# A change to a kernel

A Trainium2 kernel in Tile for eight cores. Each change is traced through the code before it is run; then its result is given, and at the end why.

## The inputs

From the reference program:

~~~python
kernel_name = 'mk_xattn_seq_d2_seqx_r4_04096b'
~~~

The reference program's inputs, by name, type and shape, before any split over the cores:

~~~text
x: bfloat16 [32, 112, 320]
ctx_2048: bfloat16 [32, 375, 512]
fside_S_0: bfloat16 [112]
L0_xattn_Wq: bfloat16 [320, 320]
L0_xattn_Wk: bfloat16 [320, 512]
L0_xattn_Wv: bfloat16 [320, 512]
L0_xattn_Wk_ip: bfloat16 [320, 512]
L0_xattn_Wv_ip: bfloat16 [320, 512]
L0_xattn_Wo: bfloat16 [320, 320]
L0_xattn_bo: bfloat16 [320]
L1_xattn_W_q: bfloat16 [320, 320]
L1_xattn_W_k: bfloat16 [512, 320]
L1_xattn_W_v: bfloat16 [512, 320]
L1_xattn_W_k_ip: bfloat16 [512, 320]
L1_xattn_W_v_ip: bfloat16 [512, 320]
L1_xattn_W_out: bfloat16 [320, 320]
L1_xattn_b_out: bfloat16 [320]
~~~

## The kernel

This version passes the check below. Parts that the changes do not touch are left out, as marked.

~~~python
import ml_dtypes
import numpy as np
from concourse import mybir
import concourse.bass as bass
F32 = mybir.dt.float32
BF = mybir.dt.bfloat16
AF = mybir.ActivationFunctionType
ALU = mybir.AluOpType
AX = mybir.AxisListType
I32 = mybir.dt.int32
SH = ("core_a", "core_b", "hbm")
NB, S, C, T, E, H = 4, 112, 320, 375, 512, 20
TXT0, TXT1 = 77, 371
KP = 400
OFF = (0, 128, 192)
ROWS0 = (128, 128, 119)
# ... lines 17 to 22 stand in the diff
def _tables():
    p = np.arange(128)
    k = p % 32
    ident = np.eye(128)
    bones = (p[:, None] // 16 == p[None, :] // 16)
    b4 = ((k >= 16) & (k < 20)) * 1.0
    def strip(cols):
        t = np.zeros((128, 72))
        for c, v in cols.items():
            t[:, c] = v
        return t
    mt = (p < 77) * 1.0
    ss = [strip({31: mt, 32: 1 - mt}), strip({32: 1.0}), strip({31: 1.0, 39: 1.0}), strip({31: 1.0}), strip({31: b4})]
# ... lines 36 to 38 left out
    s0 = sel(lambda r, c, g: r == 2 * g + c // 16)
    s1 = sel(lambda r, c, g: ((r == g) & (c < 16)) | ((r == 8 + g) & (c >= 16) & (c < 20)))
    s4 = sel(lambda r, c, g: (r == g) & (c >= 16) & (c < 20))
    tb = np.concatenate([bones, ident] + ss + [s0, s1, s4], 1).astype(np.float32).astype(ml_dtypes.bfloat16)
    mA = (p // 16 % 2 == 0) * 1.0
    fl = np.where((k >= 8) & (k < 13), 1e-12, 1.0)
    tf = np.stack([mA, 1 - mA, mt, 1 - mt, 0.25 * b4, b4, fl], 1)
    return np.ascontiguousarray(tb), np.ascontiguousarray(tf.astype(np.float32))
def kernel(tc, ins, outs):
# ... lines 48 to 55 left out
    def pool(name, bufs=1, psum=False):
# ... lines 57 to 62 left out
    wk = pool("wk", 2)
    vp = pool("vp", 2)
    pp = pool("pp", 16)
    kp0 = pool("kp0", 2)
    prp = pool("prp", 6)
    psc = pool("psc", 1, True)
    pacc = pool("pacc", 1, True)
    pgen = pool("pgen", 4, True)
    def ct(shape, dt, name):
        return cst.tile(shape, dt, name=name)
    tb = ct([128, tb_np.shape[1]], BF, "tb")
    tf = ct([128, tf_np.shape[1]], F32, "tf")
    bones, ident = tb[:, 0:128], tb[:, 128:256]
    def strip(i, first):
        o = 256 + 72 * i + 31 - first
        return tb[:, o:o + 32]
# ... lines 79 to 91 left out
    ctxT = ct([128, 4, 1536], BF, "ctxT")
# ... lines 93 to 99 left out
    e0, e1, e2, e3 = [pair_tile(f"e{i}") for i in range(4)]
# ... lines 101 to 105 left out
    xT = sqT("xT", xf, 448)
    WqT = sqT("WqT", ins["L0_xattn_Wq"], C)
    WviT = wT(e1[:, 0], ins["L0_xattn_Wv_ip"])
    WvT = wT(e1[:, 1], ins["L0_xattn_Wv"])
# ... lines 110 to 121 left out
    Wki1 = wload(e2[:, 0], ins["L1_xattn_W_k_ip"])
    Wk1 = wload(e2[:, 1], ins["L1_xattn_W_k"])
    Wv1 = wload(e3[:, 0], ins["L1_xattn_W_v"])
    Wvi1 = wload(e3[:, 1], ins["L1_xattn_W_v_ip"])
    Wq1 = ct([128, 3, C], BF, "Wq1")
    nc.sync.dma_start(out=Wq1[:, 0:2, :], in_=ins["L1_xattn_W_q"][0:256, :].rearrange("(k p) c -> p k c", p=128))
    nc.sync.dma_start(out=Wq1[:, 2, :], in_=ins["L1_xattn_W_q"][192:320, :])
    Wout = ct([128, 5, C], BF, "Wout")
# ... lines 130 to 134 left out
    bout = ct([1, C], BF, "bout")
    nc.sync.dma_start(out=bout[:], in_=ins["L1_xattn_b_out"][:].unsqueeze(0))
    mbc = ct([128, S], BF, "mbc")
    nc.sync.dma_start(out=mbc[:], in_=ins["fside_S_0"][:].unsqueeze(0).broadcast_to([128, S]))
    KT1 = ct([128, 3, NB, KP], BF, "KT1")
    nc.gpsimd.memset(KT1[:, :, :, T:KP], 0.0)
    V1 = ct([128, NB, 3, H, 32], BF, "V1")
    nc.gpsimd.memset(V1[:, :, :, :, 20:32], 0.0)
    U = ct([128, NB, 3, T + 1], BF, "U")
    xTb = ct([128, 3, 448], BF, "xTb")
    x1T = ct([128, 3, 448], BF, "x1T")
    WoT = ct([128, 5, C], BF, "WoT")
    q2 = [ct([128, 3, NB, 2, S], BF, f"q2_{l}") for l in range(2)]
    thr = [ct([128, NB, 3], F32, f"thr{l}") for l in range(2)]
    qmx = [ct([128, NB, 3], F32, f"qmx{l}") for l in range(2)]
    res = ct([S, NB, C], BF, "res")
    def gen():
        return pgen.tile([128, 512], F32, name="gen")
    cnt = [0]
    def evac(o, i, eng=None):
        if eng is None:
            cnt[0] += 1
            eng = "a" if cnt[0] % 2 else "v"
        if eng == "a":
            nc.scalar.activation(o, i, AF.Copy)
        else:
            nc.vector.tensor_copy(o, i)
    def kproj(dst, W, b, t0, t1, mc):
        g = gen()
        n = t1 - t0
        for kc in range(4):
            nc.tensor.matmul(g[:, 0:n], W[:, kc, OFF[mc]:OFF[mc] + 128], ctxT[:, kc, b * T + t0:b * T + t1],
                             start=kc == 0, stop=kc == 3)
        nc.vector.tensor_copy(dst[:, mc, t0:t1], g[:, 0:n])
    def kproj0(dst, b, mc):
        g = gen()
        for t0, t1, W in ((0, TXT0, WkT), (TXT0, T, WkiT)):
            for kc in range(4):
                nc.tensor.matmul(g[:, t0:t1], W[:, kc, OFF[mc]:OFF[mc] + 128], ctxT[:, kc, b * T + t0:b * T + t1],
                                 start=kc == 0, stop=kc == 3)
        nc.vector.tensor_copy(dst[:, mc, 0:T], g[:, 0:T])
    def vproj(W, b, tk):
        g = gen()
        for kc in range(4):
# ... lines 179 to 196 stand in the diff
                lo = 64 if kc == 2 else 0
                nc.tensor.matmul(g[:, mc * S:(mc + 1) * S], W[lo:128, kc, OFF[mc]:OFF[mc] + 128],
                                 src[lo:128, kc, b * S:(b + 1) * S], start=kc == 0, stop=kc == 2)
        gq = g[:, 0:3 * S]
        sq = wk.tile([128, 3 * S], BF, name="sq")
        nc.scalar.activation(sq[:], gq, AF.Square)
# ... lines 203 to 213 stand in the diff
    G_R = (0, 2, 0, 2, 2)
    GO = (0, 2, 1, 3, 4)
    class Scores:
        def __init__(self, l):
            self.l = l
        def pair(self, b, blks, K):
            ps = psc.tile([128, 2, 512], F32, name="ps")
            p = pp.tile([128, 2, 2, 224], BF, name="p")
            n = len(blks)
            for s, (g, tk) in enumerate(blks):
                mc, r0 = G_MC[g], G_R[g]
                for r in range(2):
                    lo = 32 * (r0 + r)
                    nc.tensor.matmul(ps[:, r, s * 224:(s + 1) * 224],
                                     K[lo:lo + 32, mc, tk * 128:(tk + 1) * 128],
                                     q2[self.l][lo:lo + 32, mc, b, :, :], start=True, stop=True)
            src = ps[:, :, 0:224 * n].rearrange("p r (s q) -> p s r q", s=n)
            if self.l:
                nc.scalar.activation(p[:, 0:n], src, AF.Exp, scale=0.25, bias=mC1[:])
            else:
                nc.scalar.activation(p[:, 0:n], src, AF.Exp, scale=0.25)
            return [(k, (p, s)) for s, k in enumerate(blks)]
    mC1 = ct([128, 1], F32, "mC1")
    nc.gpsimd.memset(mC1[:], -C1)
    def pv(acc, c0, blocks, rows, stat, first=None, **kw):
        for tk in range(3):
            p, s = blocks[tk]
            n = rows[tk]
            for j in range(4):
                st = tk == 0 if first is None else (first and tk == 0)
                nc.tensor.matmul(acc[32 * j:32 * j + 32, c0:c0 + S], stat(tk, j)[0:n],
                                 p[0:n, s, j // 2, (j % 2) * S:(j % 2 + 1) * S], start=st, stop=tk == 2,
                                 tile_position=(0, 32 * j), skip_group_check=first is not None)
    def spread(i, F, g, o):
# ... lines 248 to 260 stand in the diff
        t = wk.tile(shp, F32, name=name + "t")
        nc.vector.tensor_scalar(y[:].bitcast(I32), x.bitcast(I32), 1, None, ALU.arith_shift_right)
        nc.vector.tensor_scalar(y[:].bitcast(I32), y[:].bitcast(I32), -1, 0x5F3759DF, ALU.mult, ALU.add)
        for o in (y[:], out):
            nc.vector.scalar_tensor_tensor(t[:], x, -0.5, y[:], ALU.mult, ALU.mult)
            nc.vector.tensor_tensor(t[:], t[:], y[:], ALU.mult)
            nc.vector.scalar_tensor_tensor(o, t[:], 1.5, y[:], ALU.add, ALU.mult)
    wo_e = shr.tile([128, 3, H, 2, 16], BF, name="wo_e", tag="big")
    nc.gpsimd.memset(wo_n[64:128, 2, :], 0.0)
    for cc in range(3):
# ... lines 271 to 339 stand in the diff
            for cc in range(3):
                n = 64 if cc == 2 else 128
                nc.tensor.transpose(t[:, cc * 128:cc * 128 + n], wo_e[0:n, cc, 4 * g:4 * g + 4].rearrange("p h u d -> p (h u d)"),
                                    ident[0:n, 0:n])
            evac(WoT[:, g, :], t[:, 0:C])
# ... lines 345 to 350 stand in the diff
        nc.vector.tensor_tensor(sqS[:], ipc, ipc, ALU.mult)
        gn = gen()
        for kc in range(4):
            nc.tensor.matmul(gn[:, 0:16], ones128[:], sqS[:, kc].rearrange("p b t -> p (b t)"), start=kc == 0, stop=kc == 3)
        nm = wk.tile([128, 16], F32, name="nm")
        nc.vector.tensor_scalar(nm[:], gn[:, 0:16], 1e-24, None, ALU.max)
        nr = wk.tile([128, 16], F32, name="nr")
# ... lines 358 to 379 stand in the diff
            n = T - k * 128
            for kc in range(4):
                nc.tensor.matmul(g[:, 0:n], ctxT[:, kc, a:a + 128], ctxT[:, kc, a:a + n], start=kc == 0, stop=kc == 3)
            m = min(128, n)
            nc.vector.tensor_copy(U[:, b, k, k * 128:k * 128 + m], g[:, 0:m])
            if n > 128:
# ... lines 386 to 523 stand in the diff
    def flags():
        fl = wk.tile([128, 2, NB, 3], F32, name="fl")
        for l in range(2):
            nc.vector.tensor_tensor(fl[:, l], qmx[l][:], thr[l][:], ALU.is_gt)
        fr = wk.tile([128, 1], F32, name="fr")
        nc.vector.tensor_reduce(fr[:], fl[:].rearrange("p l b m -> p (l b m)"), AX.X, ALU.max)
        fb = wk.tile([128, 1], BF, name="fb")
        nc.vector.tensor_copy(fb[:], fr[:])
        g = gen()
        nc.tensor.matmul(g[0:1, 0:128], fb[:], ident, start=True, stop=True)
        nc.vector.tensor_reduce(fr[0:1], g[0:1, 0:128], AX.X, ALU.max)
        nc.vector.tensor_copy(myf[:], fr[0:1].broadcast_to([1, 16]))
    def flags_send():
        with tc.collective(replica_groups=[list(range(8))], shared_outs=[allf[:]], sems=1) as cc:
            (recv,) = cc.sems
            cc.remote_dma_broadcast_einops(allf[:], myf[:], remote_sem=recv, repeat="R p f -> S p R f")
            cc.wait_inc(recv, 16, acquire=[allf[:]])
# ... lines 541 to 571 stand in the diff
            (recv,) = cc.sems
            cc.remote_dma_broadcast_einops(every[b][:], src[:, b, :], remote_sem=recv, repeat="R p f -> S p R f")
            cc.wait_inc(recv, 16, acquire=[every[b][:]])
        nc.sync.dma_start(out=out[:, :, :].rearrange("(r b) s c -> b s r c", b=NB)[b], in_=every[b][:])
    flags_send()
    for b in range(NB):
        send(res, b)
    for cm in reversed(pools[2:]):
        cm.__exit__(None, None, None)
    flag = nc.values_load(flag_i[0:1, 0:1], min_val=0, max_val=1)
    with tc.If(flag > 0):
        exact_path(tc, ins, send, tb_d, tf_d)
    for cm in reversed(pools[:2]):
        cm.__exit__(None, None, None)
def exact_path(tc, ins, send, tb_d, tf_d):
    nc = tc.nc
    pools = []
    def pool(name, bufs=1, psum=False):
        cm = tc.psum_pool(name=name, bufs=bufs) if psum else tc.sbuf_pool(name=name, bufs=bufs)
        pools.append(cm)
        return cm.__enter__()
    cst = pool("x_cst")
    wk = pool("x_wk", 2)
    ps = pool("x_ps", 2, True)
    def ct(shape, name, dt=BF):
        return cst.tile(shape, dt, name="x_" + name)
    def wt(shape, name, dt=BF):
        return wk.tile(shape, dt, name="x_" + name)
    def bank(name="x_g", dt=F32):
        return ps.tile([128, 512], F32, name=name) if dt == F32 else ps.tile([128, 1024], BF, name=name)
    ident = ct([128, 128], "ident")
# ... lines 603 to 638 left out
    res = ct([S, NB, C], "res")
# ... lines 640 to 668 left out
        ob = wt([128, 1, C], "ob")
# ... lines 670 to 682 left out
        xT = transposed(wt([128, 3, S], "xT"), xn, S, C)
# ... lines 684 to 696 left out
        x1 = wt([128, 1, C], "x1")
        finish_layer(o[0:S, 0:C], W0["o"], bias[0], xn[0:S, 0, :], x1[0:S, 0, :])
        xT = transposed(wt([128, 3, S], "xT"), x1, S, C)
        V = natural(W1["v"], cT, 0, TXT1, "va")
# ... lines 701 to 703 left out
        sq = wt([S, E], "sq", F32)
# ... lines 705 to 751 left out
~~~

## The check

Each version is built for the chip and then run in the instruction-level simulator with its race detector on. The run must end, and the outputs must be finite and agree with the reference within bounds. A version can fail by a data race, a semaphore race, a deadlock, NaN or inf, wrong values, a read of memory that it has not written, or a refusal by the build. The simulator fills memory that was never written with NaN and refuses most reads of bytes that still belong to an earlier tile. Tile gives a tile its slot at its first write; tiles of one tag take their slots in the order in which the code first writes them, while other ready work may be reordered; a deadlock over slots is found when the kernel is built. The race detector takes semaphore waits and drains, with what follows from them, as order. Queue order serves between TensorE's matmuls and transposes, except in the row-tile case below; on another engine it does not order a compute instruction's write after an earlier compute instruction's read, whatever the distance. It also counts as data races, when nothing orders them, two engines on one PSUM bank and 32-partition quadrant, reads included; two matmuls from different row tiles of one tiling mode into one bank and quadrant; and two Pool instructions in which different Q7 cores both read or both write the same 16 partitions, the cores being counted from each operand's start partition. A wait on an engine's compute instruction covers its earlier compute instructions. Most reads of SBUF or PSUM bytes last written under another tensor's name are refused, padding included.

## Change 1, to the kernel above

~~~diff
--- before.py
+++ after.py
@@ -17,6 +17,11 @@
 ROWS1 = (128, 128, 115)
 LIM0 = (4.0 * 60.0) ** 2
 LIM1 = (4.0 * 37.0) ** 2
+RK0, RX, RV0, RWO, RL1 = 4000.0, 7000.0, 10000.0, 14000.0, 22000.0
+RC = (5000.0, 12000.0, 16000.0, 20000.0)
+DUE0 = (11000.0, 28000.0, 62000.0, 96000.0)
+DUE1 = (42000.0, 76000.0, 110000.0, 130000.0)
+SLACK = 60.0
 C1 = 6.0
 def input_shard_spec():
     return {"x": (SH, None, None), "ctx_2048": (SH, None, None)}
@@ -179,18 +184,19 @@
             a = b * T + tk * 128
             nc.tensor.matmul(g[:, 0:C], ctxT[:, kc, a:a + 128], W[:, kc, :], start=kc == 0, stop=kc == 3)
         return g[:, 0:C].rearrange("p (h d) -> p h d", h=H)
-    def limits(l, b, K):
+    def lim_a(l, b, K):
         m = wk.tile([128, 3], F32, name="mabs")
         nc.vector.tensor_reduce(m[:], K[:, :, 0:T], AX.X, ALU.max, apply_absolute_value=True)
         m2 = wk.tile([128, 4], BF, name="m2")
         nc.vector.tensor_tensor(m2[:, 0:3], m[:], m[:], ALU.mult)
+        return m2
+    def lim_b(l, b, m2):
         g = gen()
         nc.tensor.matmul(g[:, 0:3], bones, m2[:, 0:3], start=True, stop=True)
         r = thr[l][:, b, :]
         nc.vector.tensor_scalar(r, g[:, 0:3], (1.0 / LIM0, 1.0 / LIM1)[l], 1e-20, ALU.mult, ALU.add)
         nc.vector.reciprocal(r, r)
-        return r
-    def qproj(l, b, W, src, lim):
+    def q_a(l, b, W, src):
         g = gen()
         for mc in range(3):
             for kc in range(3):
@@ -203,11 +209,13 @@
         qs = wk.tile([128, 3, 2, S], BF, name="qs")
         for e in range(2):
             nc.scalar.activation(qs[:, :, e, :], gq.rearrange("p (m s) -> p m s", m=3), AF.Copy, scale=tf[:, e:e + 1])
+        return sq, qs
+    def q_b(l, b, sq, qs):
         qn = gen()
         nc.tensor.matmul(qn[:, 0:3 * S], bones, sq[:], start=True, stop=True)
         qv = qn[:, 0:3 * S].rearrange("p (m s) -> p m s", m=3)
         gt = wk.tile([128, 3, S], BF, name="gt")
-        nc.vector.tensor_tensor(gt[:], qv, lim.unsqueeze(2).broadcast_to([128, 3, S]), ALU.is_le)
+        nc.vector.tensor_tensor(gt[:], qv, thr[l][:, b, :].unsqueeze(2).broadcast_to([128, 3, S]), ALU.is_le)
         nc.vector.tensor_tensor(q2[l][:, :, b], qs[:], gt[:].unsqueeze(2).broadcast_to([128, 3, 2, S]), ALU.mult)
         nc.vector.tensor_reduce(qmx[l][:, b, :], qv, AX.X, ALU.max)
     G_MC = (0, 0, 1, 1, 2)
@@ -248,13 +256,12 @@
         for j in range(4):
             nc.tensor.matmul(o[32 * j:32 * j + 32], selm(i, g)[32 * j:32 * j + 32], F[32 * j:32 * j + 32, :],
                              start=True, stop=True, tile_position=(32 * j, 32 * j))
-    def spread_mul(i, F, dst, other, dt=None):
-        for g0, g1 in ((0, 4), (4, 5)):
-            n = (g1 - g0) * S
-            gx = gen()
-            for g in range(g0, g1):
-                spread(i, F, g, gx[:, (g - g0) * S:(g - g0 + 1) * S])
-            nc.vector.tensor_tensor(dst[:, g0:g1, :], gx[:, 0:n].rearrange("p (g s) -> p g s", s=S), other[:, g0:g1, :], ALU.mult)
+    def spread_mul(i, F, dst, other, g0, g1):
+        n = (g1 - g0) * S
+        gx = gen()
+        for g in range(g0, g1):
+            spread(i, F, g, gx[:, (g - g0) * S:(g - g0 + 1) * S])
+        nc.vector.tensor_tensor(dst[:, g0:g1, :], gx[:, 0:n].rearrange("p (g s) -> p g s", s=S), other[:, g0:g1, :], ALU.mult)
     def rsqrt(x, out, name):
         shp = list(x.shape)
         y = wk.tile(shp, F32, name=name + "y")
@@ -271,69 +278,101 @@
         nc.gpsimd.tensor_copy(wo_e[:, cc], wo_n[:, cc].rearrange("p (h d) -> p h d", h=H).unsqueeze(2).broadcast_to([128, H, 2, 16]))
     for i in range(3):
         nc.gpsimd.tensor_scalar(xTb[:, i, :], xT[:, i, :], bo[:, i:i + 1], None, ALU.add)
+    A_, D_, P_ = "act", "dve", "pool"
+    class Step:
+        def __init__(self, f, pe, posts, deps, due, gen=0, ps=0, take=(), give=()):
+            self.f, self.pe, self.posts, self.deps, self.due = f, pe, posts, list(deps), due
+            self.use = [("gen", gen), ("ps", ps)]
+            self.take, self.give = take, give
+            self.done = None
+    steps = []
+    def add(f, pe, posts=(), deps=(), due=0.0, **kw):
+        st = Step(f, pe, list(posts), deps, due, **kw)
+        steps.append(st)
+        return st
+    def at(t):
+        st = Step(None, 0, [], [], 0)
+        st.done = t
+        return st
     SEQ = [(0, 0), (0, 1), (0, 2), (2, 0), (2, 1), (2, 2), (1, 0), (1, 1), (1, 2), (3, 0), (3, 1), (3, 2),
            (4, 0), (4, 1), (4, 2)]
-    class L0:
-        def __init__(self, b):
-            self.b = b
-        def proj(self):
-            b = self.b
-            def k(mc):
-                if mc == 0:
-                    self.K = kp0.tile([128, 3, KP], BF, name="KT0")
-                    nc.gpsimd.memset(self.K[:, :, T:KP], 0.0)
-                kproj0(self.K, b, mc)
-            def q():
-                qproj(0, b, WqT, xT, limits(0, b, self.K))
-            def v(i):
-                if i == 0:
-                    self.V = vp.tile([128, 3, H, 32], BF, name="V0")
-                    nc.gpsimd.memset(self.V[:, 1:3, :, 0:16], 0.0)
-                    nc.vector.tensor_scalar(self.V[:, 0, :, 0:16], vproj(WvT, b, 0), tf[:, 2:3], None, ALU.mult)
-                elif i == 1:
-                    nc.scalar.activation(self.V[:, 0, :, 16:32], vproj(WviT, b, 0), AF.Copy, scale=tf[:, 3:4])
-                else:
-                    nc.scalar.activation(self.V[:, i - 1, :, 16:32], vproj(WviT, b, i - 1), AF.Copy)
-            return [lambda i=i: k(i) for i in range(3)] + [q] + [lambda i=i: v(i) for i in range(4)]
-        def steps(self):
-            b = self.b
-            d = {}
-            def s(i):
-                d.update(sc0.pair(b, SEQ[2 * i:2 * i + 2], self.K))
-            def v(i):
-                if i == 0:
-                    self.A = pacc.tile([128, 512], F32, name="accA")
-                    self.B = pacc.tile([128, 512], F32, name="accB")
-                    self.pvs = wk.tile([128, 5, S], BF, name="pvs")
-                g = GO[i]
-                blk = [d[g, tk] for tk in range(3)]
-                pv(self.B, S, blk, ROWS0, lambda tk, j: strip(0 if tk == 0 else 1, 2 * i), first=i == 0)
-                if i == 4:
-                    pv(self.B, 0, blk, ROWS0, lambda tk, j: self.V[:, tk, 4 * g + j, :], first=False)
-                else:
-                    pv(self.A, i * S, blk, ROWS0, lambda tk, j: self.V[:, tk, 4 * g + j, :])
-            def e1():
-                self.F = wk.tile([128, S], BF, name="F")
-                zc = wk.tile([128, S], F32, name="zc")
-                nc.vector.tensor_scalar(zc[:], self.B[:, S:2 * S], 1e-30, None, ALU.max)
-                nc.scalar.activation(self.pvs[:, 0:4, :], self.A[:, 0:4 * S].rearrange("p (g s) -> p g s", s=S), AF.Copy)
-                nc.scalar.activation(self.pvs[:, 4, :], self.B[:, 0:S], AF.Copy)
-                nc.vector.reciprocal(zc[:], zc[:])
-                nc.vector.tensor_copy(self.F[:], zc[:])
-            def e2():
-                self.o0 = wk.tile([128, 5, S], BF, name="o0")
-                spread_mul(0, self.F, self.o0, self.pvs)
-            def e3():
-                gx = gen()
-                for cc in range(3):
-                    for i in range(5):
-                        nc.tensor.matmul(gx[:, cc * S:(cc + 1) * S], WoT[:, GO[i], OFF[cc]:OFF[cc] + 128], self.o0[:, i, :],
-                                         start=i == 0, stop=i == 4)
-                nc.vector.tensor_tensor(x1T[:, :, b * S:(b + 1) * S], gx[:, 0:3 * S].rearrange("p (c s) -> p c s", c=3),
-                                        xTb[:, :, b * S:(b + 1) * S], ALU.add)
-            sl = [lambda i=i: s(i) for i in range(8)]
-            vl = [lambda i=i: v(i) for i in range(5)]
-            return sl, vl, [e1, e2, e3]
+    def score_of(i):
+        return sorted({k // 2 for k in range(3 * i, 3 * i + 3)})
+    RDY = {"k0": at(RK0), "x": at(RX), "v0": at(RV0), "wo": at(RWO), "l1": at(RL1), "ctx": [at(t) for t in RC]}
+    def proj0(b, due, st):
+        c = [RDY["ctx"][b]]
+        def k(mc):
+            if mc == 0:
+                st["K"] = kp0.tile([128, 3, KP], BF, name="KT0")
+                nc.gpsimd.memset(st["K"][:, :, T:KP], 0.0)
+            kproj0(st["K"], b, mc)
+        def v(i):
+            if i == 0:
+                st["V"] = vp.tile([128, 3, H, 32], BF, name="V0")
+                nc.gpsimd.memset(st["V"][:], 0.0)
+                nc.scalar.activation(st["V"][:, 0, :, 0:16], vproj(WvT, b, 0), AF.Copy, scale=tf[:, 2:3])
+            elif i == 1:
+                nc.scalar.activation(st["V"][:, 0, :, 16:32], vproj(WviT, b, 0), AF.Copy, scale=tf[:, 3:4])
+            else:
+                nc.scalar.activation(st["V"][:, i - 1, :, 16:32], vproj(WviT, b, i - 1), AF.Copy)
+        prev = []
+        ks = []
+        for mc in range(3):
+            ks.append(add(lambda mc=mc: k(mc), 780, [(D_, 480)], c + [RDY["k0"]] + ks[:1], due - 6000 + 100 * mc, gen=1, take=("kp0",) if mc == 0 else ()))
+        la = add(lambda: st.update(m2=lim_a(0, b, st["K"])), 0, [(D_, 1300), (D_, 150)], ks, due - 4500)
+        lb = add(lambda: lim_b(0, b, st["m2"]), 60, [(D_, 130), (D_, 150)], [la], due - 2500, gen=1)
+        qa = add(lambda: st.update(zip(("sq", "qs"), q_a(0, b, WqT, xT))), 550, [(A_, 340), (A_, 430), (A_, 430)], [RDY["x"]], due - 4600, gen=1)
+        st["q"] = add(lambda: q_b(0, b, st["sq"], st["qs"]), 180, [(D_, 440), (D_, 440), (D_, 420)], [lb, qa], due - 2000, gen=1)
+        st["k"] = ks
+        st["v"] = []
+        for i in range(4):
+            st["v"].append(add(lambda i=i: v(i), 660, [(A_, 420)], c + [RDY["v0"]] + st["v"][:1], due - 1500 + 1000 * i, gen=1, take=("vp",) if i == 0 else ()))
+    def att0(b, due, st, prev):
+        d = {}
+        q, V = st["q"], st["v"]
+        def s(i):
+            d.update(sc0.pair(b, SEQ[2 * i:2 * i + 2], st["K"]))
+        def v(i):
+            if i == 0:
+                st["A"] = pacc.tile([128, 512], F32, name="accA")
+                st["B"] = pacc.tile([128, 512], F32, name="accB")
+                st["pvs"] = wk.tile([128, 5, S], BF, name="pvs")
+            g = GO[i]
+            blk = [d[g, tk] for tk in range(3)]
+            pv(st["B"], S, blk, ROWS0, lambda tk, j: strip(0 if tk == 0 else 1, 2 * i), first=i == 0)
+            if i == 4:
+                pv(st["B"], 0, blk, ROWS0, lambda tk, j: st["V"][:, tk, 4 * g + j, :], first=False)
+            else:
+                pv(st["A"], i * S, blk, ROWS0, lambda tk, j: st["V"][:, tk, 4 * g + j, :])
+        def e1():
+            st["F"] = wk.tile([128, S], BF, name="F")
+            zc = wk.tile([128, S], F32, name="zc")
+            nc.vector.tensor_scalar(zc[:], st["B"][:, S:2 * S], 1e-30, None, ALU.max)
+            nc.scalar.activation(st["pvs"][:, 0:4, :], st["A"][:, 0:4 * S].rearrange("p (g s) -> p g s", s=S), AF.Copy)
+            nc.scalar.activation(st["pvs"][:, 4, :], st["B"][:, 0:S], AF.Copy)
+            nc.vector.reciprocal(zc[:], zc[:])
+            nc.vector.tensor_copy(st["F"][:], zc[:])
+            st["o0"] = wk.tile([128, 5, S], BF, name="o0")
+        def e3():
+            gx = gen()
+            for cc in range(3):
+                for i in range(5):
+                    nc.tensor.matmul(gx[:, cc * S:(cc + 1) * S], WoT[:, GO[i], OFF[cc]:OFF[cc] + 128], st["o0"][:, i, :],
+                                     start=i == 0, stop=i == 4)
+            nc.vector.tensor_tensor(x1T[:, :, b * S:(b + 1) * S], gx[:, 0:3 * S].rearrange("p (c s) -> p c s", c=3),
+                                    xTb[:, :, b * S:(b + 1) * S], ALU.add)
+        S_, V_ = [], []
+        for i in range(8):
+            S_.append(add(lambda i=i: s(i), 250, [(A_, 830 if i < 7 else 480)], [q], due + 1200 * i, ps=1, take=("pp",),
+                          give=("kp0",) if i == 7 else ()))
+        for i in range(5):
+            V_.append(add(lambda i=i: v(i), 380, [], [S_[k] for k in score_of(i)] + V + V_[-1:], due + 3600 * i * 0.667 + 3000,
+                          take=("acc",) if i == 0 else (), give=("vp",) + ("pp",) * 8 if i == 4 else ()))
+        e = due + 14000
+        f1 = add(e1, 0, [(A_, 430), (A_, 170), (D_, 200), (D_, 900), (D_, 250)], [V_[4]], e, give=("acc",))
+        f2 = [add(lambda g0=g0, g1=g1: spread_mul(0, st["F"], st["o0"], st["pvs"], g0, g1), 80 * (g1 - g0), [(D_, 130 * (g1 - g0))], [f1], e + 1500, gen=1)
+              for g0, g1 in ((0, 4), (4, 5))]
+        st["x1"] = add(e3, 950, [(D_, 450)], f2 + [wo_step], e + 2000, gen=1)
     def wo_prep():
         for g in range(5):
             t = pgen.tile([128, 1024], BF, name="gen")
@@ -345,6 +384,11 @@
     ctxS = ct([128, 4, NB, 4, 32], BF, "ctxS")
     Vip = ct([128, NB, C + 16], BF, "Vip")
     rn = ct([128, 2, NB * 4], F32, "rn")
+    ones128 = ct([128, 128], BF, "ones128")
+    nc.gpsimd.memset(ones128[:], 1.0)
+    one_row = ct([1, S], BF, "one_row")
+    nc.gpsimd.memset(one_row[:], 1.0)
+    sc0, sc1 = Scores(0), Scores(1)
     def rn_prep():
         sqS = wk.tile([128, 4, NB, 4], BF, name="sqS")
         ipc = ctxT[:, :, 0:1500].rearrange("p k (b t) -> p k b t", b=NB)[:, :, :, TXT1:T]
@@ -358,22 +402,27 @@
         rsqrt(nm[:], nr[:], "nm")
         for i in range(2):
             nc.vector.tensor_scalar(rn[:, i], nr[:], (0.25, 0.5)[i], None, ALU.mult)
-    def ip_prep():
+    def ctxS_prep():
         nc.gpsimd.memset(ctxS[:], 0.0)
         nc.gpsimd.memset(Vip[:, :, C:C + 16], 0.0)
         for kc in range(4):
             src = ctxT[:, kc, 0:1500].rearrange("p (b t) -> p b t", b=NB)[:, :, TXT1:T].unsqueeze(2).broadcast_to([128, NB, 4, 4])
             nc.gpsimd.tensor_copy(ctxS[:, kc, :, :, 16:20], src)
-        for b in range(NB):
-            g = gen()
+    def vip_prep(b):
+        g = gen()
+        for kc in range(4):
+            nc.tensor.matmul(g[:, 0:C], ctxS[:, kc, b].rearrange("p j c -> p (j c)"), Wvi1[:, kc, :], start=kc == 0, stop=kc == 3)
+        nc.scalar.activation(Vip[:, b, 0:C], g[:, 0:C], AF.Copy)
+    def kip_proj():
+        g = gen()
+        for mc in range(3):
             for kc in range(4):
-                nc.tensor.matmul(g[:, 0:C], ctxS[:, kc, b].rearrange("p j c -> p (j c)"), Wvi1[:, kc, :], start=kc == 0, stop=kc == 3)
-            evac(Vip[:, b, 0:C], g[:, 0:C])
-    def l1_proj(b):
-        def k(mc):
-            kproj(KT1[:, :, b], Wk1, b, 0, TXT1, mc)
-        def v(tk):
-            nc.scalar.activation(V1[:, b, tk, :, 0:16], vproj(Wv1, b, tk), AF.Copy)
+                nc.tensor.matmul(g[:, 16 * mc:16 * mc + 16], Wki1[:, kc, OFF[mc]:OFF[mc] + 128],
+                                 ctxT[:, kc, 0:1500].rearrange("p (b t) -> p b t", b=NB)[:, :, TXT1:T], start=kc == 0, stop=kc == 3)
+        for mc in range(3):
+            nc.vector.tensor_copy(KT1[:, mc, :, TXT1:T], g[:, 16 * mc:16 * mc + 16].rearrange("p (b t) -> p b t", b=NB))
+    def proj1(b, due, st, st0):
+        c = [RDY["ctx"][b], RDY["l1"]]
         def gram(k):
             g = gen()
             a = b * T + k * 128
@@ -386,138 +435,120 @@
                 nc.vector.tensor_scalar(U[:, b, k, (k + 1) * 128:T], g[:, 128:n], 2.0, None, ALU.mult)
             nc.gpsimd.tensor_tensor(V1[:, b, k, :, 16:20], U[:, b, k, TXT1:T].unsqueeze(1).broadcast_to([128, H, 4]),
                                     rn[:, 1 if k == 2 else 0, 4 * b:4 * b + 4].unsqueeze(1).broadcast_to([128, H, 4]), ALU.mult)
-        return [lambda i=i: k(i) for i in range(3)] + [lambda i=i: v(i) for i in range(3)] + [lambda i=i: gram(i) for i in range(3)]
-    def kip_proj():
-        for mc in range(3):
-            g = gen()
-            for kc in range(4):
-                nc.tensor.matmul(g[:, 0:16], Wki1[:, kc, OFF[mc]:OFF[mc] + 128],
-                                 ctxT[:, kc, 0:1500].rearrange("p (b t) -> p b t", b=NB)[:, :, TXT1:T], start=kc == 0, stop=kc == 3)
-            nc.vector.tensor_copy(KT1[:, mc, :, TXT1:T], g[:, 0:16].rearrange("p (b t) -> p b t", b=NB))
-    class L1:
-        def __init__(self, b):
-            self.b = b
-        def q(self):
-            qproj(1, self.b, Wq1, x1T, limits(1, self.b, KT1[:, :, self.b]))
-        def steps(self):
-            b = self.b
-            d = {}
-            st = self
-            def s(i):
-                d.update(sc1.pair(b, SEQ[2 * i:2 * i + 2], KT1[:, :, b]))
-            def v(i):
-                if i == 0:
-                    st.A = pacc.tile([128, 512], F32, name="accA")
-                    st.B = pacc.tile([128, 512], F32, name="accB")
-                    st.pvs = wk.tile([128, 5, S], BF, name="pvs")
-                g = GO[i]
-                blk = [d[g, tk] for tk in range(3)]
-                pv(st.B, S, blk, ROWS1, lambda tk, j: strip(2, i), first=i == 0)
-                if i == 4:
-                    pv(st.B, 0, blk, ROWS1, lambda tk, j: V1[:, b, tk, 4 * g + j, :], first=False)
-                else:
-                    pv(st.A, i * S, blk, ROWS1, lambda tk, j: V1[:, b, tk, 4 * g + j, :])
-            pr = {}
-            def u(i, m):
-                g = GO[i]
-                n = ROWS1[m]
-                up = gen()
-                for k in range(m + 1):
-                    p, sl = d[g, k]
-                    kn = ROWS1[k]
-                    nc.tensor.matmul(up[0:n, 0:448], U[0:kn, b, k, m * 128:m * 128 + n],
-                                     p[0:kn, sl].rearrange("p r q -> p (r q)"), start=k == 0, stop=k == m)
-                p, sl = d[g, m]
-                t = prp.tile([128, 1, 2, 224], BF, name="pr")
-                nc.vector.tensor_tensor(t[0:n, 0], up[0:n, 0:448].rearrange("p (r q) -> p r q", r=2), p[0:n, sl], ALU.mult)
-                pr[i, m] = (t, 0)
-            def n(i):
-                pv(st.B, 2 * S, [pr[i, m] for m in range(3)], ROWS1, lambda tk, j: strip(3, 8 + i), first=False)
-            def e1():
-                zz = wk.tile([128, S], F32, name="zz")
-                nc.scalar.activation(zz[:], st.B[:, S:2 * S], AF.Square, scale=tf[:, 6:7])
-                nc.vector.tensor_tensor(zz[:], st.B[:, 2 * S:3 * S], zz[:], ALU.max)
-                nc.scalar.activation(st.pvs[:, 0:4, :], st.A[:, 0:4 * S].rearrange("p (g s) -> p g s", s=S), AF.Copy)
-                nc.scalar.activation(st.pvs[:, 4, :], st.B[:, 0:S], AF.Copy)
-                st.F = wk.tile([128, S], BF, name="F")
-                rsqrt(zz[:], st.F[:], "zr")
-            def e2():
-                st.ob = wk.tile([128, 5, S], BF, name="ob")
-                spread_mul(1, st.F, st.ob, st.pvs)
-            def e3():
-                fu = wk.tile([128, 5, S], BF, name="fu")
-                for i0, i1 in ((0, 2), (2, 5)):
-                    gx = gen()
-                    for i in range(i0, i1):
-                        mc, r0 = G_MC[GO[i]], G_R[GO[i]]
-                        for j in range(4):
-                            lo = 32 * (r0 + j // 2)
-                            nc.tensor.matmul(gx[32 * j:32 * j + 32, (i - i0) * S:(i - i0 + 1) * S], KT1[lo:lo + 32, mc, b, TXT1 - 16:TXT1 + 16],
-                                             q2[1][lo:lo + 32, mc, b, j % 2, :], start=True, stop=True, tile_position=(lo, 32 * j))
-                    n = (i1 - i0) * S
-                    nc.vector.scalar_tensor_tensor(fu[:, i0:i1, :].rearrange("p g s -> p (g s)"), gx[:, 0:n], tf[:, 4:5],
-                                                   st.ob[:, i0:i1, :].rearrange("p g s -> p (g s)"), ALU.mult, ALU.add)
-                st.pe = wk.tile([128, 5, S], BF, name="pe")
-                nc.scalar.activation(st.pe[:], fu[:], AF.Exp, scale=tf[:, 5:6])
-            def e4():
-                z4 = gen()
-                for g in range(5):
-                    for j in range(4):
-                        nc.tensor.matmul(z4[32 * j:32 * j + 32, 0:S], strip(4, g)[32 * j:32 * j + 32], st.pe[32 * j:32 * j + 32, g, :],
-                                         start=g == 0, stop=g == 4, tile_position=(32 * j, 32 * j))
-                z4s = wk.tile([128, S], F32, name="z4s")
-                nc.vector.tensor_scalar(z4s[:], z4[:, 0:S], 1e-30, None, ALU.max)
-                nc.vector.reciprocal(z4s[:], z4s[:])
-                st.F4 = wk.tile([128, S], BF, name="F4")
-                nc.vector.tensor_tensor(st.F4[:], z4s[:], mbc[:], ALU.mult)
-            def e5():
-                st.pn = wk.tile([128, 5, S], BF, name="pn")
-                spread_mul(2, st.F4, st.pn, st.pe)
-                st.o1 = wk.tile([128, 5, S], BF, name="o1")
-                for g0, g1 in ((0, 4), (4, 5)):
-                    gi = gen()
-                    for g in range(g0, g1):
-                        for j in range(4):
-                            h = 4 * GO[g] + j
-                            nc.tensor.matmul(gi[32 * j:32 * j + 32, (g - g0) * S:(g - g0 + 1) * S], Vip[32 * j:32 * j + 32, b, 16 * h:16 * h + 32],
-                                             st.pn[32 * j:32 * j + 32, g, :], start=True, stop=True, tile_position=(32 * j, 32 * j))
-                    n = (g1 - g0) * S
-                    nc.vector.tensor_tensor(st.o1[:, g0:g1, :], gi[:, 0:n].rearrange("p (g s) -> p g s", s=S), st.ob[:, g0:g1, :], ALU.add)
-            def e6():
-                go = gen()
-                ov = go[0:S, 0:C]
-                for g in range(5):
-                    nc.tensor.matmul(ov, st.o1[:, g, :], Wout[:, GO[g], :], start=g == 0, stop=False, skip_group_check=True)
-                nc.tensor.matmul(ov, one_row[:], bout[:], start=False, stop=False, skip_group_check=True)
-                for kc in range(3):
-                    lo = 64 if kc == 2 else 0
-                    w = 64 if kc == 2 else 128
-                    nc.tensor.matmul(go[0:S, kc * 128:kc * 128 + w], x1T[lo:128, kc, b * S:(b + 1) * S], ident[lo:128, lo:128],
-                                     start=False, stop=kc == 2, skip_group_check=True)
-                nc.scalar.activation(res[:, b, :], ov, AF.Copy)
-            sl = [lambda i=i: s(i) for i in range(8)]
-            vl = [lambda i=i: v(i) for i in range(5)]
-            ul = [[lambda i=i, m=m: u(i, m) for m in range(3)] for i in range(5)]
-            nl = [lambda i=i: n(i) for i in range(5)]
-            return sl, vl, ul, nl, [e1, e2, e3, e4, e5, e6]
-    ones128 = ct([128, 128], BF, "ones128")
-    nc.gpsimd.memset(ones128[:], 1.0)
-    one_row = ct([1, S], BF, "one_row")
-    nc.gpsimd.memset(one_row[:], 1.0)
-    sc0, sc1 = Scores(0), Scores(1)
-    def merge(main, fill):
-        k = 0
-        for i, f in enumerate(main):
-            f()
-            while k < len(fill) and (k + 1) * len(main) <= (i + 1) * len(fill):
-                fill[k]()
-                k += 1
-        for f in fill[k:]:
-            f()
-    l0 = [L0(b) for b in range(NB)]
-    l1 = [L1(b) for b in range(NB)]
-    for f in l0[0].proj():
-        f()
+        ks = [add(lambda mc=mc: kproj(KT1[:, :, b], Wk1, b, 0, TXT1, mc), 770, [(D_, 480)], c, due - 9000 + 100 * mc, gen=1) for mc in range(3)]
+        la = add(lambda: st.update(m2=lim_a(1, b, KT1[:, :, b])), 0, [(D_, 1300), (D_, 150)], ks + [kip_step], due - 5500)
+        lb = add(lambda: lim_b(1, b, st["m2"]), 60, [(D_, 130), (D_, 150)], [la], due - 4000, gen=1)
+        qa = add(lambda: st.update(zip(("sq", "qs"), q_a(1, b, Wq1, x1T))), 550, [(A_, 340), (A_, 430), (A_, 430)], [st0["x1"], RDY["l1"]], due - 4600, gen=1)
+        st["q"] = add(lambda: q_b(1, b, st["sq"], st["qs"]), 180, [(D_, 440), (D_, 440), (D_, 420)], [lb, qa], due - 2500, gen=1)
+        st["v"] = [add(lambda i=i: nc.scalar.activation(V1[:, b, i, :, 0:16], vproj(Wv1, b, i), AF.Copy), 660, [(A_, 420)], c, due - 4000 + 300 * i, gen=1)
+                   for i in range(3)]
+        st["u"] = [add(lambda k=k: gram(k), 2.05 * (T - 128 * k), [(D_, 200), (D_, 330 - 130 * k), (P_, 400)], c + [rn_step], due - 3500 + 300 * k, gen=1)
+                   for k in range(3)]
+    def att1(b, due, st, last):
+        d = {}
+        pr = {}
+        def s(i):
+            d.update(sc1.pair(b, SEQ[2 * i:2 * i + 2], KT1[:, :, b]))
+        def v(i):
+            if i == 0:
+                st["A"] = pacc.tile([128, 512], F32, name="accA")
+                st["B"] = pacc.tile([128, 512], F32, name="accB")
+                st["pvs"] = wk.tile([128, 5, S], BF, name="pvs")
+            g = GO[i]
+            blk = [d[g, tk] for tk in range(3)]
+            pv(st["B"], S, blk, ROWS1, lambda tk, j: strip(2, i), first=i == 0)
+            if i == 4:
+                pv(st["B"], 0, blk, ROWS1, lambda tk, j: V1[:, b, tk, 4 * g + j, :], first=False)
+            else:
+                pv(st["A"], i * S, blk, ROWS1, lambda tk, j: V1[:, b, tk, 4 * g + j, :])
+        def u(i, m):
+            g = GO[i]
+            n = ROWS1[m]
+            up = gen()
+            for k in range(m + 1):
+                p, sl = d[g, k]
+                kn = ROWS1[k]
+                nc.tensor.matmul(up[0:n, 0:448], U[0:kn, b, k, m * 128:m * 128 + n],
+                                 p[0:kn, sl].rearrange("p r q -> p (r q)"), start=k == 0, stop=k == m)
+            p, sl = d[g, m]
+            t = prp.tile([128, 1, 2, 224], BF, name="pr")
+            nc.vector.tensor_tensor(t[0:n, 0], up[0:n, 0:448].rearrange("p (r q) -> p r q", r=2), p[0:n, sl], ALU.mult)
+            pr[i, m] = (t, 0)
+        def n(i):
+            pv(st["B"], 2 * S, [pr[i, m] for m in range(3)], ROWS1, lambda tk, j: strip(3, 8 + i), first=False)
+        def e1():
+            zz = wk.tile([128, S], F32, name="zz")
+            nc.scalar.activation(zz[:], st["B"][:, S:2 * S], AF.Square, scale=tf[:, 6:7])
+            nc.vector.tensor_tensor(zz[:], st["B"][:, 2 * S:3 * S], zz[:], ALU.max)
+            nc.scalar.activation(st["pvs"][:, 0:4, :], st["A"][:, 0:4 * S].rearrange("p (g s) -> p g s", s=S), AF.Copy)
+            nc.scalar.activation(st["pvs"][:, 4, :], st["B"][:, 0:S], AF.Copy)
+            st["F"] = wk.tile([128, S], BF, name="F")
+            rsqrt(zz[:], st["F"][:], "zr")
+            for nm in ("ob", "fu", "pe", "pn", "o1"):
+                st[nm] = wk.tile([128, 5, S], BF, name=nm)
+        def e3(i0, i1):
+            gx = gen()
+            for i in range(i0, i1):
+                mc, r0 = G_MC[GO[i]], G_R[GO[i]]
+                for j in range(4):
+                    lo = 32 * (r0 + j // 2)
+                    nc.tensor.matmul(gx[32 * j:32 * j + 32, (i - i0) * S:(i - i0 + 1) * S], KT1[lo:lo + 32, mc, b, TXT1 - 16:TXT1 + 16],
+                                     q2[1][lo:lo + 32, mc, b, j % 2, :], start=True, stop=True, tile_position=(lo, 32 * j))
+            w = (i1 - i0) * S
+            nc.vector.scalar_tensor_tensor(st["fu"][:, i0:i1, :].rearrange("p g s -> p (g s)"), gx[:, 0:w], tf[:, 4:5],
+                                           st["ob"][:, i0:i1, :].rearrange("p g s -> p (g s)"), ALU.mult, ALU.add)
+            nc.scalar.activation(st["pe"][:, i0:i1, :], st["fu"][:, i0:i1, :], AF.Exp, scale=tf[:, 5:6])
+        def e4():
+            z4 = gen()
+            for g in range(5):
+                for j in range(4):
+                    nc.tensor.matmul(z4[32 * j:32 * j + 32, 0:S], strip(4, g)[32 * j:32 * j + 32], st["pe"][32 * j:32 * j + 32, g, :],
+                                     start=g == 0, stop=g == 4, tile_position=(32 * j, 32 * j))
+            z4s = wk.tile([128, S], F32, name="z4s")
+            nc.vector.tensor_scalar(z4s[:], z4[:, 0:S], 1e-30, None, ALU.max)
+            nc.vector.reciprocal(z4s[:], z4s[:])
+            st["F4"] = wk.tile([128, S], BF, name="F4")
+            nc.vector.tensor_tensor(st["F4"][:], z4s[:], mbc[:], ALU.mult)
+        def e5(g0, g1):
+            gi = gen()
+            for g in range(g0, g1):
+                for j in range(4):
+                    h = 4 * GO[g] + j
+                    nc.tensor.matmul(gi[32 * j:32 * j + 32, (g - g0) * S:(g - g0 + 1) * S], Vip[32 * j:32 * j + 32, b, 16 * h:16 * h + 32],
+                                     st["pn"][32 * j:32 * j + 32, g, :], start=True, stop=True, tile_position=(32 * j, 32 * j))
+            w = (g1 - g0) * S
+            nc.vector.tensor_tensor(st["o1"][:, g0:g1, :], gi[:, 0:w].rearrange("p (g s) -> p g s", s=S), st["ob"][:, g0:g1, :], ALU.add)
+        def e6():
+            go = gen()
+            ov = go[0:S, 0:C]
+            nc.tensor.matmul(ov, one_row[:], bout[:], start=True, stop=False, skip_group_check=True)
+            for kc in range(3):
+                lo = 64 if kc == 2 else 0
+                w = 64 if kc == 2 else 128
+                nc.tensor.matmul(go[0:S, kc * 128:kc * 128 + w], x1T[lo:128, kc, b * S:(b + 1) * S], ident[lo:128, lo:128],
+                                 start=False, stop=False, skip_group_check=True)
+            for g in range(5):
+                nc.tensor.matmul(ov, st["o1"][:, g, :], Wout[:, GO[g], :], start=False, stop=g == 4, skip_group_check=True)
+            nc.scalar.activation(res[:, b, :], ov, AF.Copy)
+        S_, V_, N_ = [], [], []
+        for i in range(8):
+            S_.append(add(lambda i=i: s(i), 250, [(A_, 830 if i < 7 else 480)], [st["q"]], due + 1900 * i, ps=1, take=("pp",)))
+        for i in range(5):
+            sc = [S_[k] for k in score_of(i)]
+            V_.append(add(lambda i=i: v(i), 380, [], sc + st["v"] + st["u"] + V_[-1:], due + 3000 + 3200 * i, take=("acc",) if i == 0 else ()))
+            U_ = [add(lambda i=i, m=m: u(i, m), 235 * (m + 1), [(D_, 560)], sc + st["u"] + V_[i:], due + 3300 + 3200 * i + 500 * m, gen=1, take=("prp",)) for m in range(3)]
+            N_.append(add(lambda i=i: n(i), 200, [], U_ + N_[-1:], due + 6500 + 3200 * i, give=("prp",) * 3 + (("pp",) * 8 if i == 4 else ())))
+        e = due + 20000
+        f1 = add(e1, 0, [(A_, 200), (A_, 430), (A_, 170), (D_, 300)] + [(D_, 270)] * 8, [N_[4], V_[4]], e, give=("acc",))
+        G2 = ((0, 4), (4, 5))
+        f2 = [add(lambda g0=g0, g1=g1: spread_mul(1, st["F"], st["ob"], st["pvs"], g0, g1), 80 * (g1 - g0), [(D_, 130 * (g1 - g0))], [f1], e + 1000, gen=1)
+              for g0, g1 in G2]
+        f3 = [add(lambda i0=i0, i1=i1: e3(i0, i1), 90 * (i1 - i0), [(D_, 70 + 117 * (i1 - i0)), (A_, 190 + 95 * (i1 - i0))], f2, e + 2000, gen=1) for i0, i1 in ((0, 2), (2, 5))]
+        f4 = add(e4, 320, [(D_, 250), (D_, 900), (D_, 310)], f3, e + 3000, gen=1)
+        f5 = [add(lambda g0=g0, g1=g1: spread_mul(2, st["F4"], st["pn"], st["pe"], g0, g1), 80 * (g1 - g0), [(D_, 130 * (g1 - g0))], [f4], e + 4000, gen=1)
+              for g0, g1 in G2]
+        f6 = [add(lambda g0=g0, g1=g1: e5(g0, g1), 70 * (g1 - g0), [(D_, 130 * (g1 - g0))], f5, e + 5000, gen=1) for g0, g1 in G2]
+        st["out"] = add(e6, 1200, [(A_, 330)], f6, e + 6000, gen=1)
     flag_i = fix.tile([1, 1], mybir.dt.int32, name="flag_i")
     allf = fix.tile([1, 8, 16], BF, name="allf")
     myf = fix.tile([1, 16], BF, name="myf")
@@ -541,31 +572,66 @@
         fr = wk.tile([1, 1], F32, name="fs")
         nc.vector.tensor_reduce(fr[:], allf[:].rearrange("p r f -> p (r f)"), AX.X, ALU.max)
         nc.vector.tensor_copy(flag_i[:], fr[:])
-    fills = {
-        (0, 0): [wo_prep] + l0[1].proj() + [rn_prep],
-        (0, 1): [kip_proj] + l1_proj(0) + [l1[0].q, ip_prep],
-        (1, 0): l0[2].proj(),
-        (0, 2): l1_proj(1) + [l1[1].q],
-        (1, 1): l0[3].proj(),
-        (0, 3): l1_proj(2) + [l1[2].q],
-        (1, 2): l1_proj(3) + [l1[3].q, flags],
-        (1, 3): [],
-    }
-    tail = []
-    for l, b in ((0, 0), (0, 1), (1, 0), (0, 2), (1, 1), (0, 3), (1, 2), (1, 3)):
-        t = tail + [None] * (8 - len(tail))
-        if l == 0:
-            sl, vl, el = l0[b].steps()
-            main = [sl[0], sl[1], t[0], t[1], sl[2], t[2], vl[0], sl[3], t[3], vl[1], sl[4], t[4], sl[5], t[5], vl[2], sl[6], t[6], vl[3], sl[7]]
-            tail = [vl[4]] + el
-        else:
-            sl, vl, ul, nl, el = l1[b].steps()
-            main = [sl[0], sl[1], t[0], t[1], sl[2], t[2], vl[0]] + ul[0] + [t[3], sl[3], vl[1]] + ul[1] + [nl[0], t[4], sl[4], sl[5], vl[2]] + ul[2] + \
-                [nl[1], t[5], sl[6], vl[3]] + ul[3] + [nl[2], t[6], sl[7], vl[4]] + [nl[3]]
-            tail = [lambda u=ul[4] + [nl[4]]: [f() for f in u]] + el
-        merge([f for f in main if f], fills[l, b])
-    for f in tail:
-        f()
+    wo_step = add(wo_prep, 1100, [(A_, 400), (D_, 400)], [RDY["wo"]], DUE0[0] + 9000, gen=2)
+    rn_step = add(rn_prep, 60, [(D_, 2500)], [RDY["ctx"][3]], DUE1[0] - 9000, gen=1)
+    kip_step = add(kip_proj, 400, [(D_, 300)], [RDY["ctx"][3], RDY["l1"]], DUE1[0] - 9000, gen=1)
+    cs_step = add(ctxS_prep, 0, [(P_, 3000)], [RDY["ctx"][3]], DUE1[0] - 5000)
+    s0 = [{} for _ in range(NB)]
+    s1 = [{} for _ in range(NB)]
+    for b in range(NB):
+        proj0(b, DUE0[b], s0[b])
+        att0(b, DUE0[b], s0[b], None)
+    for b in range(NB):
+        vs = add(lambda b=b: vip_prep(b), 660, [(A_, 420)], [cs_step, RDY["l1"]], DUE1[b] + 8000, gen=1)
+        proj1(b, DUE1[b], s1[b], s0[b])
+        att1(b, DUE1[b], s1[b], b == NB - 1)
+        s1[b]["vip"] = vs
+    add(flags, 60, [(D_, 700)], [s0[b]["q"] for b in range(NB)] + [s1[b]["q"] for b in range(NB)], DUE1[3] + 9000, gen=1)
+    def plan(steps):
+        clk = {"pe": 0.0, A_: 0.0, D_: 0.0, P_: 0.0}
+        bank = {"gen": [0.0] * 4, "ps": [0.0]}
+        tok = {"acc": [0.0], "kp0": [0.0] * 2, "vp": [0.0] * 2, "prp": [0.0] * 6, "pp": [0.0] * 16}
+        todo, order = list(steps), []
+        while todo:
+            best = None
+            for st in todo:
+                if any(x.done is None for x in st.deps):
+                    continue
+                need = {}
+                for t in st.take:
+                    need[t] = need.get(t, 0) + 1
+                if any(len(tok[t]) < k for t, k in need.items()):
+                    continue
+                r = max([clk["pe"] if st.pe else 0.0] + [x.done + 110 for x in st.deps] + [sorted(tok[t])[k - 1] for t, k in need.items()])
+                for k, n in st.use:
+                    if n:
+                        r = max(r, sorted(bank[k])[n - 1])
+                key = (max(r, clk["pe"] + SLACK), st.due)
+                if best is None or key < best[0]:
+                    best = (key, r, st)
+            assert best, "no step can run"
+            _, r, st = best
+            todo.remove(st)
+            order.append(st)
+            t = r + st.pe
+            if st.pe:
+                clk["pe"] = t
+            for t_ in st.take:
+                tok[t_].remove(min(tok[t_]))
+            for e, c in st.posts:
+                t = max(t + 110, clk[e]) + c
+                clk[e] = t
+            st.done = t
+            for k, n in st.use:
+                for _ in range(n):
+                    bank[k].remove(min(bank[k]))
+                    bank[k].append(t + 110)
+            for t_ in st.give:
+                tok[t_].append(t)
+        return order
+    with tc.manual_schedule(engines={mybir.EngineType.PE}):
+        for st in plan(steps):
+            st.f()
     every = [shr.tile([S, 8, C], BF, name=f"every{b}", tag=f"e{b}") for b in range(NB)]
     def send(src, b):
         with tc.collective(replica_groups=[list(range(8))], shared_outs=[every[b][:]], sems=1) as cc:
~~~

### Trace

1. Hunks in order.
- Planning constants `RK0`, `RX`, `RC`, `DUE0`, `DUE1`, `SLACK`.
- `limits` becomes `lim_a` (tile `m2`) and `lim_b` (`gen`, `thr`). `qproj` becomes `q_a` (`gen`, `sq`, `qs`) and `q_b` (`gen`, `gt`, `q2`, `qmx`).
- `spread_mul` handles one group range per call.
- `Step`, `add` and `at`; `proj0`/`att0` replace `L0`. V0 is cleared whole and evacuated on ScalarE.
- `ip_prep` is split into `ctxS_prep` and `vip_prep`. `kip_proj` uses one bank. `proj1`/`att1` replace `L1`; `e6` starts with the bias.
- `plan` orders the steps by a timing model, and they are issued under `tc.manual_schedule(engines={mybir.EngineType.PE})`.

2. `kip_proj`: three groups at columns 0, 16 and 32 of one bank. Does each `start` spoil an earlier group? The Trainium skill's PSUM page says that the flag clears bits and leaves data. Each group is complete before the next starts, and the copies come after all three. Values hold.

3. `e6`: `nc.tensor.matmul(ov, one_row[:], bout[:], start=True, ...)` covers all 112 by 320 outputs. The identity matmuls then hit columns 0:128, 128:256 and 256:320, and the five `Wout` matmuls end the group. Every bit is set before any accumulation, so the sum is the old one.

4. V0: `nc.gpsimd.memset(st["V"][:], 0.0)` precedes the ScalarE writes in code and Tile orders them. Blocks 1 and 2 keep zeros in 0:16. The scale `tf[:, 2:3]` is a [128, 1] operand, which ACTIVATE takes. Legal.

5. Code order replaces dependencies, so each reader must follow its writer in `plan`. `q_b` has `[lb, qa]`, the scores have `[q]`, and `u` has its scores and `st["u"]`. `la` of layer 1 has `ks + [kip_step]`, so KT1's last columns come first. `f6` lacks the `vip_prep` step, since `s1[b]["vip"] = vs` is used nowhere. Its due time is DUE1[b]+8000 against e+5000 = DUE1[b]+25000 for `f6`, and its inputs are ready at about 23 µs. It is chosen first in practice, although no edge enforces it.

6. Tokens: `plan` tracks acc, kp0, vp, prp and pp. Is every tag with long-lived tiles tracked? `sq` and `qs` come from `wk = pool("wk", 2)`. They are now written in `q_a` and read in `q_b`, which are separate steps, with no token. Before, both halves ran inside one `qproj`. How far apart can they fall?

7. Layer 0's `q_a` depends on `[RDY["x"]]` alone, so all four are ready at 7000+110. Hand run of `plan`:
- `k` of b=0 needs ctx and k0: ready at 5110, three times 780, PE clock 7450.
- `q_a(0,0)` is 7450 to 8000.
- `la(0,0)` needs the last k: 7450+110+480 = 8040, plus 110 = 8150. At clock 8000 the key of `q_a(0,1)` is (8060, 23400), below (8150, 6500). `q_a(0,1)` runs to 8550.
- `la` is next, with key (8610, 6500). It posts 1300 and 150 on VectorE, so `lb` is ready only near 9.8 µs.
- Layer-0 V waits for 10110 and ctx 1 for 12110. The only ready steps are `q_a(0,2)` at 8550 and `q_a(0,3)` at 9100. `gen` times are 7370 and 8150 for those, so no bank holds them back. Both are issued, to 9650.
All four `q_a` therefore precede `q_b(0,0)` in TensorE order.

8. Is that a deadlock at once? `sq(0,0)` and `sq(0,1)` hold the two slots. The evacuations of (0,2) and (0,3) wait, keeping two of four `gen` banks. `lb(0,0)` and `q_b(0,0)` use the remaining two, which cycle. `q_b(0,0)` then frees a slot for (0,2), and `q_b(0,1)` one for (0,3). Nothing stops yet; the two slots are then held by (0,2) and (0,3).

9. The next `sq` writer is `q_a(1,0)`, after `x1` of b=0. It gets a slot only when `q_b(0,2)` or `q_b(0,3)` has run. Which comes first on TensorE, `q_b(1,0)` or `q_b(0,2)`? Dues: `q_b(1,0)` is 42000-2500 = 39500 and `q_b(0,2)` is 62000-2000 = 60000.

10. `q_b(0,2)` needs `k` of b=2, which takes a kp0 token. There are two, held by b=0 and b=1, and the first is given back at S7 of `att0(0)`. With one ps slot, a score step costs about 250+110+830+110 = 1300. The four early `q_a` push ScalarE's clock to about 13.8 µs, so S7 ends around 24 to 26 µs. The chain from there is k (2340), `la` (1300+150 plus hops), `lb`, `q_b`: about 5 µs after TensorE gives it time.

11. `q_b(1,0)` needs S7, V4, `e1` (about 2.5 µs), `spread_mul`, `e3` (950+450), `q_a` (550 plus about 1.5 µs on ScalarE): about 8 to 9 µs after S7, near 34 µs. Its other leg (`ks`, `la`, `lb` of layer 1) starts at 22110.

12. Can b=2 fit between? From 22 to 34 µs TensorE also has, with smaller dues: layer-1 k (2310), kip (400), grams (about 1519), V1 (1980), the rest of att0(0) with its tail (about 3 µs), att0(1) scores and pv (about 3 µs), vip(0) (660, due 50000). That is about 12.9 µs for about 12.2 µs. Ties in ready time go to the smaller due, and `k` of b=2 has 56000 and upward. It is starved until about the time `q_b(1,0)` becomes ready, and needs 5 µs more. So `q_b(1,0)` is very likely ordered ahead of `q_b(0,2)`. The margin rests on a hand estimate.

13. Consequence: TensorE is fixed in that order. `q_b(1,0)`'s matmul reads `sq(1,0)`. ScalarE cannot write it, as both slots belong to (0,2) and (0,3). Those are released by `q_b(0,2)`/`q_b(0,3)`, which stand behind `q_b(1,0)` on TensorE. This is a cycle, and the reordering of ScalarE or VectorE work cannot break it. `qs` is held by the same blocks, but `q_b(1,0)`'s matmul does not read it.

14. Other tags: `m2` is read by `lb` soon after `la`. For acc, the next V0 needs the token given at `e1`. For pp, 16 tokens serve two attentions, and the smaller due finishes first. No second certain fault appears.

15. Weighing: arithmetic, legality and races look sound. The untracked two-slot `sq`, filled by early layer-0 projections, closes a slot cycle at `q_b(1,0)`, which the build would report. The doubt is the estimated order in step 12. The forecast is a deadlock found at build.

Verdict before the run: it deadlocks (chance of passing: 27 in 100).

### Result

The version deadlocked.

~~~text
concourse.bass_interp.DeadlockException: Deadlock detected!
Tile KT0_1733 (needed by I-1734, InstMemset from kernel.py::307) is waiting for a slot of tag 'KT0' (without tag= or offset=, a tile's tag is its name) of pool 'kp0' (bufs=2); all of that tag's slots are held by KT0_331, KT0_921.
Tile V0_1771 (needed by I-1772, InstMemset from kernel.py::312) is waiting for a slot of tag 'V0' (without tag= or offset=, a tile's tag is its name) of pool 'vp' (bufs=2); all of that tag's slots are held by V0_1034, V0_485.
Tile sq_872 (needed by I-873, InstActivation from kernel.py::208) is waiting for a slot of tag 'sq' (without tag= or offset=, a tile's tag is its name) of pool 'wk' (bufs=2); all of that tag's slots are held by sq_293, sq_308.
If the tiles on a line above must be live at the same time, raise bufs= for their tag or give some of them another tag.
Core 0, ins I-875, InstActivation from kernel.py::211 deadlocked waiting for instruction I-873, InstActivation from kernel.py::208 to start in instruction I-875
Core 0, ins I-876, InstActivation from kernel.py::211 deadlocked waiting for instruction I-873, InstActivation from kernel.py::208 to start in instruction I-876
Core 0, ins I-876, InstActivation from kernel.py::211 deadlocked waiting for instruction I-875, InstActivation from kernel.py::211 to start in instruction I-876
Core 0, ins I-934, InstMatmult from kernel.py::215 deadlocked waiting for instruction I-873, InstActivation from kernel.py::208 to complete in instruction I-934
Core 0, ins I-936, InstTensorTensor from kernel.py::218 deadlocked waiting for instruction I-934, InstMatmult from kernel.py::215 to complete in instruction I-936
Core 0, ins I-937, InstTensorTensor from kernel.py::219 deadlocked waiting for instruction I-875, InstActivation from kernel.py::211 to complete in instruction I-937
[cut]
~~~

## Why change 1 failed

Another version passed the same check. Against the failing version (the hunks that bear on the fault; 3 others are left out):

~~~diff
--- before.py
+++ after.py
@@ -319,10 +319,10 @@
         ks = []
         for mc in range(3):
             ks.append(add(lambda mc=mc: k(mc), 780, [(D_, 480)], c + [RDY["k0"]] + ks[:1], due - 6000 + 100 * mc, gen=1, take=("kp0",) if mc == 0 else ()))
-        la = add(lambda: st.update(m2=lim_a(0, b, st["K"])), 0, [(D_, 1300), (D_, 150)], ks, due - 4500)
-        lb = add(lambda: lim_b(0, b, st["m2"]), 60, [(D_, 130), (D_, 150)], [la], due - 2500, gen=1)
-        qa = add(lambda: st.update(zip(("sq", "qs"), q_a(0, b, WqT, xT))), 550, [(A_, 340), (A_, 430), (A_, 430)], [RDY["x"]], due - 4600, gen=1)
-        st["q"] = add(lambda: q_b(0, b, st["sq"], st["qs"]), 180, [(D_, 440), (D_, 440), (D_, 420)], [lb, qa], due - 2000, gen=1)
+        la = add(lambda: st.update(m2=lim_a(0, b, st["K"])), 0, [(D_, 1300), (D_, 150)], ks, due - 4500, take=("m2",))
+        lb = add(lambda: lim_b(0, b, st["m2"]), 60, [(D_, 130), (D_, 150)], [la], due - 2500, gen=1, give=("m2",))
+        qa = add(lambda: st.update(zip(("sq", "qs"), q_a(0, b, WqT, xT))), 550, [(A_, 340), (A_, 430), (A_, 430)], [RDY["x"]], due - 4600, gen=1, take=("sq",))
+        st["q"] = add(lambda: q_b(0, b, st["sq"], st["qs"]), 180, [(D_, 440), (D_, 440), (D_, 420)], [lb, qa], due - 2000, gen=1, give=("sq",))
         st["k"] = ks
         st["v"] = []
         for i in range(4):
@@ -436,10 +436,10 @@
             nc.gpsimd.tensor_tensor(V1[:, b, k, :, 16:20], U[:, b, k, TXT1:T].unsqueeze(1).broadcast_to([128, H, 4]),
                                     rn[:, 1 if k == 2 else 0, 4 * b:4 * b + 4].unsqueeze(1).broadcast_to([128, H, 4]), ALU.mult)
         ks = [add(lambda mc=mc: kproj(KT1[:, :, b], Wk1, b, 0, TXT1, mc), 770, [(D_, 480)], c, due - 9000 + 100 * mc, gen=1) for mc in range(3)]
-        la = add(lambda: st.update(m2=lim_a(1, b, KT1[:, :, b])), 0, [(D_, 1300), (D_, 150)], ks + [kip_step], due - 5500)
-        lb = add(lambda: lim_b(1, b, st["m2"]), 60, [(D_, 130), (D_, 150)], [la], due - 4000, gen=1)
-        qa = add(lambda: st.update(zip(("sq", "qs"), q_a(1, b, Wq1, x1T))), 550, [(A_, 340), (A_, 430), (A_, 430)], [st0["x1"], RDY["l1"]], due - 4600, gen=1)
-        st["q"] = add(lambda: q_b(1, b, st["sq"], st["qs"]), 180, [(D_, 440), (D_, 440), (D_, 420)], [lb, qa], due - 2500, gen=1)
+        la = add(lambda: st.update(m2=lim_a(1, b, KT1[:, :, b])), 0, [(D_, 1300), (D_, 150)], ks + [kip_step], due - 5500, take=("m2",))
+        lb = add(lambda: lim_b(1, b, st["m2"]), 60, [(D_, 130), (D_, 150)], [la], due - 4000, gen=1, give=("m2",))
+        qa = add(lambda: st.update(zip(("sq", "qs"), q_a(1, b, Wq1, x1T))), 550, [(A_, 340), (A_, 430), (A_, 430)], [st0["x1"], RDY["l1"]], due - 4600, gen=1, take=("sq",))
+        st["q"] = add(lambda: q_b(1, b, st["sq"], st["qs"]), 180, [(D_, 440), (D_, 440), (D_, 420)], [lb, qa], due - 2500, gen=1, give=("sq",))
         st["v"] = [add(lambda i=i: nc.scalar.activation(V1[:, b, i, :, 0:16], vproj(Wv1, b, i), AF.Copy), 660, [(A_, 420)], c, due - 4000 + 300 * i, gen=1)
                    for i in range(3)]
         st["u"] = [add(lambda k=k: gram(k), 2.05 * (T - 128 * k), [(D_, 200), (D_, 330 - 130 * k), (P_, 400)], c + [rn_step], due - 3500 + 300 * k, gen=1)
@@ -590,7 +590,7 @@
     def plan(steps):
         clk = {"pe": 0.0, A_: 0.0, D_: 0.0, P_: 0.0}
         bank = {"gen": [0.0] * 4, "ps": [0.0]}
-        tok = {"acc": [0.0], "kp0": [0.0] * 2, "vp": [0.0] * 2, "prp": [0.0] * 6, "pp": [0.0] * 16}
+        tok = {"acc": [0.0], "kp0": [0.0] * 2, "vp": [0.0] * 2, "prp": [0.0] * 6, "pp": [0.0] * 16, "sq": [0.0] * 2, "m2": [0.0] * 2, "ep0": [0.0], "ep1": [0.0]}
         todo, order = list(steps), []
         while todo:
             best = None
~~~

The message names tag `sq` of pool `wk` (bufs=2): `sq_872` waits while `sq_293` and `sq_308` hold both slots. `q_a` writes `sq` and `q_b` reads it, and they are now separate steps; in `plan`, `tok` has no entry for that tag.

Layer 0's `qa` depends only on `RDY["x"]`, so the model orders all four early. An id count makes the holders very likely blocks 2 and 3: a `q_a` takes 15 ids, the gap from 293 to 308, and, since the model orders block 0's `k` before any `q_a`, `KT0_331` is block 1 and the waiting `KT0_1733` must be the fourth, block 3. `sq_872` is then layer 1's block 0. The first `k` of block 2, which writes `KT0_921`, is followed at once by the `q_b` matmul of layer 1's block 0, I-934.

`manual_schedule` fixes TensorE order. I-934 waits for I-873, the Square that needs a slot. The slots come free only after `q_b` of blocks 2 and 3, later on TensorE. Hence the cycle; the KT0 and V0 lines are most likely consequences. The rule of two slots per tag comes from the code and the message.

`take=("sq",)` on both `qa`, `give=("sq",)` on both `q_b`, and `"sq": [0.0] * 2` cure it: a third `q_a` cannot be ordered before an earlier `q_b`. The `m2` tokens guard a similar split; no message line shows that one failing. The steps that use `ep0` and `ep1` are not printed.

On a chip. The build stops while the instructions are being ordered, so no program exists and nothing reaches a chip.

The trace in hindsight. Steps 6 to 13 decided it, and the ids in the message bear out the order that step 12 estimated: `q_b(1,0)` stands directly behind the first `k` of block 2, so ahead of `q_b(0,2)`.

Step 7 is wrong in its times. "three times 780, PE clock 7450": the later two `k` depend on `ks[:1]`, ready at 6590, so the clock is 8150. The `q_a` steps run 8150 to 10350, not "to 9650". "`lb` is ready only near 9.8 µs": 10630. "`gen` times are 7370 and 8150": 8070 and 8850. Step 10's "about 13.8 µs" for ScalarE is 14490. The order of the four `q_a` survives.

Steps 10 to 12 rest on estimates. Step 14's pp remark is a guess. The missing `vip` edge of step 5 is untouched by the repair's printed hunks; three hunks are left out, so whether the passing version adds it is not shown.

To carry over. When a helper is split into separately ordered steps and one engine's order is fixed by hand, check that every tile living from one step to the next has its slot count tracked by the planner, and look for a third writer ordered before the first holders' last readers.
